# A change to a kernel

A Trainium2 kernel in raw Bass. Each change is traced through the code before it is run; then its result is given, and at the end why.

## The inputs

From the reference program:

~~~python
kernel_name = 'mk_gnn_ffn_d4_gnn_r32_7aec33'
~~~

The reference program's inputs, by name, type and shape:

~~~text
x: float32 [3125, 256]
src: int32 [53125]
dst: int32 [53125]
edge_attr_3: float32 [53125, 3]
edge_weight: float32 [53125]
L0_gnn_W_neigh: float32 [256, 256]
L0_gnn_W_self: float32 [256, 256]
L0_gnn_b_self: float32 [256]
L0_ffn_attention_mask: float32 [8, 1, 1, 128]
L0_ffn_wr: float32 [256, 1]
L0_ffn_br: float32 [1]
L0_ffn_w1: float32 [256, 1024]
L0_ffn_b1: float32 [1024]
L0_ffn_w2: float32 [1024, 256]
L0_ffn_b2: float32 [256]
L1_gnn_W: float32 [256, 256]
L1_gnn_a_src: float32 [8, 32]
L1_gnn_a_dst: float32 [8, 32]
L1_gnn_edge_W: float32 [256, 3]
L1_gnn_edge_b: float32 [256]
L1_gnn_bias: float32 [256]
L1_ffn_gate_w: float32 [256, 8]
L1_ffn_gate_b: float32 [8]
L1_ffn_w1: float32 [8, 256, 1024]
L1_ffn_b1: float32 [8, 1024]
L1_ffn_w2: float32 [8, 1024, 256]
L1_ffn_b2: float32 [8, 256]
L2_gnn_weight_l: float32 [256, 256]
L2_gnn_bias_l: float32 [256]
L2_gnn_weight_r: float32 [256, 256]
L2_gnn_bias_r: float32 [256]
L2_ffn_gamma: float32 [256]
L2_ffn_beta: float32 [256]
L2_ffn_Wr: float32 [256, 8]
L2_ffn_br: float32 [8]
L2_ffn_W1: float32 [8, 256, 512]
L2_ffn_b1: float32 [8, 512]
L2_ffn_W2: float32 [8, 512, 256]
L2_ffn_b2: float32 [8, 256]
L3_gnn_W1: float32 [256, 128]
L3_gnn_b1: float32 [128]
L3_gnn_W2: float32 [128, 256]
L3_gnn_b2: float32 [256]
L3_ffn_W1: float32 [256, 1024]
L3_ffn_b1: float32 [1024]
L3_ffn_Wg: float32 [1024, 8]
L3_ffn_bg: float32 [8]
L3_ffn_Wd: float32 [8, 1024, 256]
L3_ffn_bd: float32 [8, 256]
~~~

## The kernel

This version passes the check below. Parts that the changes do not touch are left out, as marked.

~~~python
import concourse.bass as bass
from concourse import mybir
from concourse.bass import ds
from contextlib import ExitStack
F32, I32, U32 = mybir.dt.float32, mybir.dt.int32, mybir.dt.uint32
ALU, ACT, AX = mybir.AluOpType, mybir.ActivationFunctionType, mybir.AxisListType
P = 128
NODES, D = 3125, 256
EDGES = 53125
NT = 26
ROWS = NT * P
FULL = NODES // P
# ... lines 13 to 19 left out
LN_FIRST = 12
BF16 = mybir.dt.bfloat16
ST = 25
SRC = ST * P
BANKS = 7
REGS = 32
CELLS = BANKS * 512
TC = ET // 4
WT = CELLS // P
class Core:
    pass
def tensors(nc, g, stack):
    def sb(name, shape, dt=F32):
        return stack.enter_context(nc.sbuf_tensor(g.tag + name, shape, dt))
    g.x = sb("x_nodes", [P, NT, D])
    g.xn = sb("xn_nodes", [P, NT, D])
    g.acc = sb("edge_sums", [P, NT, D])
    g.acct = sb("edge_sums_turned", [P, 2, ROWS])
    g.deg = sb("in_degree", [P, NT])
# ... lines 39 to 42 left out
    g.ident = sb("identity", [P, P])
    g.iota = sb("iota_row", [P, 2 * P])
    g.ones = sb("ones", [P, P])
    g.node_id = sb("node_id", [P, NT])
    g.eps = sb("eps", [P, 1])
    g.stats = sb("ln_stats", [P, NT, 6])
    g.mv = sb("ln_mean_var", [P, NT, 2])
    g.rstd = sb("ln_rstd", [P, NT])
    g.first_dst = sb("first_dst", [TC, 4])
# ... lines 52 to 57 left out
    g.ps = [stack.enter_context(nc.psum_tensor(f"bank{b}", [P, 512], F32)) for b in range(8)]
def load_graph(nc, g, a):
    with ExitStack() as stack:
        sem = lambda n: nc.alloc_semaphore(g.tag + n)
        x_cleared, x_loaded, idx_loaded = sem("x_cleared"), sem("x_loaded"), sem("idx_loaded")
        consts, ident0, win = sem("consts"), sem("ident_cleared"), sem("win_ready")
        win_sum, step = sem("win_sum"), sem("window_step")
        wi = stack.enter_context(nc.sbuf_tensor(g.tag + "window_tile", [1, ET], I32))
        df = stack.enter_context(nc.sbuf_tensor(g.tag + "dst_f", [P, ET], F32))
        block = stack.enter_context(nc.Block(g.tag + "load_graph"))
# ... lines 68 to 101 left out
        def _(pe):
            pe.wait_ge(win, 1)
            pe.wait_ge(consts, 7)
            nc.tensor.matmul(g.ps[0][:, 0:ET], g.ones[0:1, :], df[0:1, :], start=True, stop=True).then_inc(win_sum, 1)
# ... lines 106 to 119 left out
def layer_norm(nc, g, table, meanwhile=None):
    with ExitStack() as stack:
        sem = lambda n: nc.alloc_semaphore(g.tag + n)
        stat, aggr, root, inv, shifted, normed, scaled, stored = (sem("ln_" + n) for n in ("stat", "aggr", "root", "inv", "shifted", "normed", "scaled", "stored"))
        shift = stack.enter_context(nc.sbuf_tensor(g.tag + "ln_shift", [P, NT], F32))
        block = stack.enter_context(nc.Block(g.tag + "layer_norm"))
        halves, BY_ACT = ((0, LN_FIRST), (LN_FIRST, NT)), LN_FIRST + 4
        @block.vector
        def _(dve):
            def statistics(lo, hi):
                for t in range(lo, hi):
                    nc.vector.bn_stats(g.stats[:, t, :], g.x[:, t, :]).then_inc(stat, 1)
                dve.wait_ge(stat, hi)
                for t in range(lo, hi):
                    nc.vector.bn_aggr(g.mv[:, t, :], g.stats[:, t, :]).then_inc(aggr, 1)
# ... lines 135 to 150 left out
            def rooted(h):
                lo, hi = halves[h]
                act.wait_ge(aggr, hi)
                nc.scalar.activation(g.rstd[:, lo:hi], g.mv[:, lo:hi, 1], ACT.Sqrt, bias=g.eps[:, 0:1]).then_inc(root, 1)
            def normalize(lo, hi):
                for t in range(lo, hi):
                    nc.scalar.activation(g.xn[:, t, :], g.x[:, t, :], ACT.Identity, bias=shift[:, t:t + 1], scale=g.rstd[:, t:t + 1]).then_inc(scaled, 1)
# ... lines 158 to 189 left out
def turn_sums(nc, g, name, chunks, den_t=None, den=None):
    with ExitStack() as stack:
        turned, back = nc.alloc_semaphore(g.tag + name + "_turned"), [nc.alloc_semaphore(g.tag + name + f"_back{k}") for k in range(2)]
        block = stack.enter_context(nc.Block(g.tag + name + "_turn_sums"))
# ... lines 194 to 222 left out
def project(nc, g, name, weights, bias, width, stage, finish, chunks=2, meanwhile=None):
    K = len(weights)
    with ExitStack() as stack:
        sem = lambda n: nc.alloc_semaphore(g.tag + name + n)
        staged = [sem(f"_staged{k}") for k in range(K)]
        turned, lhs_ready, product, used = sem("_turned"), sem("_lhs_ready"), sem("_product"), sem("_used")
        rows = stack.enter_context(nc.sbuf_tensor(g.tag + name + "_rows", [P, 2, K, chunks * P], F32))
        lhs = stack.enter_context(nc.sbuf_tensor(g.tag + name + "_lhs", [P, 2, K * chunks * P], F32))
        block = stack.enter_context(nc.Block(g.tag + name))
# ... lines 232 to 237 left out
        def _(sp):
            if meanwhile is not None:
                meanwhile(sp)
        @block.gpsimd
        def _(pool):
            if any(who == "pool" for who, f in stage):
                with nc.gpsimd.Fori(0, NT // 2) as i:
                    for s in range(2):
                        staging(pool, "pool", 2 * i + s, s)
# ... lines 247 to 306 left out
        loaded = nc.alloc_semaphore(g.tag + name + "_loaded")
        block = stack.enter_context(nc.Block(g.tag + name + "_load"))
        @block.sync
        def _(sp):
            for dst, src in pairs:
                sp.dma_start(dst, src).then_inc(loaded, 16)
            sp.wait_ge(loaded, 16 * len(pairs))
def loads(nc, g, name, pairs):
    loaded = nc.alloc_semaphore(g.tag + name + "_loaded")
    def run(sp):
        for dst, src in pairs:
# ... lines 318 to 320 left out
def rows_in(w, c=P):
    return w.rearrange("(c p) n -> p c n", p=c)
def across(v):
    return v.rearrange("(o n) -> o n", o=1).to_broadcast([P, v.shape[0]])
def layer0_gnn(nc, g, a, table):
    with ExitStack() as stack:
        sb = lambda n, s: stack.enter_context(nc.sbuf_tensor(g.tag + n, s, F32))
        w_self, w_neigh, b_self, inv = sb("w_self", [P, 2, D]), sb("w_neigh", [P, 2, D]), sb("b_self", [1, D]), sb("inv_deg", [P, NT])
# ... lines 329 to 338 left out
        sem = lambda n: nc.alloc_semaphore(g.tag + "sum_" + n)
        sb = lambda n, s, d=F32: stack.enter_context(nc.sbuf_tensor(g.tag + "sum_" + n, s, d))
# ... lines 341 to 343 left out
        cleared, negated, far, hot, summed, added, rows_in_, row_key, stored, step, numbered, last_seen, lined, spread, ones_cast = (sem(n) for n in (
            "cleared", "negated", "far", "hot", "tile_summed", "tile_added", "rows_in", "row_key", "stored", "step", "numbered", "last_seen", "lined", "spread", "ones_cast"))
        matched, counted, turned, lifted, product, used, done = (sem(n) for n in (
            "matched", "counted", "turned", "lifted", "product", "used", "done"))
        zeros = sb("zeros", [P, SRC // 2])
        edge_w, left, addends = sb("edge_w", [P, ET]), sb("edge_w_left", [P, ET]), sb("addends", [P, ET, 4], BF16)
        rows, onehot, dist = sb("rows", [P, U, D]), sb("onehot", [P, 4, P]), sb("dist", [P, 2, P])
# ... lines 351 to 356 left out
        srcf, dstf, key, own, low, low_cell, high = (sb(n, [P, ET]) for n in ("srcf", "dstf", "key", "own", "low", "low_cell", "high"))
        high_i = sb("high_i", [P, ET], I32)
        xnt = g.acc[:, :, :].rearrange("p t d -> p (t d)").rearrange("p (c n) -> p c n", c=2)
        block = stack.enter_context(nc.Block(g.tag + "sum_edges"))
        SELF = 16
        sums = lambda t: g.ps[t % 4][:, 0:D]
# ... lines 363 to 418 left out
            def turn(n):
                if n >= 1:
                    pe.wait_ge(used, n)
                for c in range(2):
                    last = nc.tensor.transpose(g.ps[5][:, c * P:(c + 1) * P], g.xn[:, n, c * P:(c + 1) * P], g.ident[:, :])
                last.then_inc(turned, 1)
# ... lines 425 to 569 left out
        product, added = nc.alloc_semaphore(g.tag + "nb_product"), nc.alloc_semaphore(g.tag + "nb_added")
        block = stack.enter_context(nc.Block(g.tag + "neighbours"))
# ... lines 572 to 580 left out
        def _(dve):
            for t in range(NT):
                dve.wait_ge(product, t + 1)
                nc.vector.scalar_tensor_tensor(out=g.x[:, t, :], in0=g.ps[t % 8][:, 0:D], scalar=inv[:, t:t + 1], in1=g.x[:, t, :],
                                               op0=ALU.mult, op1=ALU.add).then_inc(added, 1)
            dve.wait_ge(added, NT)
def turn_nodes(nc, g, xnt):
    with ExitStack() as stack:
        turned, placed = nc.alloc_semaphore(g.tag + "turn_turned"), [nc.alloc_semaphore(g.tag + f"turn_placed{k}") for k in range(2)]
        block = stack.enter_context(nc.Block(g.tag + "turn_nodes"))
        placing = lambda t: (xnt[:, :, t * P:(t + 1) * P], g.ps[t % 4][:, 0:D].rearrange("p (c n) -> p c n", c=2))
        @block.tensor
        def _(pe):
            for t in range(NT):
                if t >= 4:
                    pe.wait_ge(placed[t % 2], (t - 4) // 2 + 1)
                nc.tensor.transpose(g.ps[t % 4][:, 0:P], g.xn[:, t, 0:P], g.ident[:, :])
                nc.tensor.transpose(g.ps[t % 4][:, P:D], g.xn[:, t, P:D], g.ident[:, :]).then_inc(turned, 1)
        @block.vector
        def _(dve):
            for t in range(0, NT, 2):
                dve.wait_ge(turned, t + 1)
                nc.vector.tensor_copy(*placing(t)).then_inc(placed[0], 1)
        @block.scalar
        def _(act):
            for t in range(1, NT, 2):
                act.wait_ge(turned, t + 1)
                nc.scalar.activation(*placing(t), ACT.Copy).then_inc(placed[1], 1)
# ... lines 609 to 616 left out
        sb = lambda n, s: stack.enter_context(nc.sbuf_tensor(g.tag + n, s, F32))
        wr, br = sb("wr_rows", [P, D]), sb("br", [P, 1])
        w1, b1, w2, b2 = sb("l0_w1", [P, 2, H0]), sb("l0_b1", [P, H0 // P]), sb("l0_w2", [P, H0 // P, D]), sb("l0_b2", [1, D])
# ... lines 620 to 631 left out
            before = s2.enter_context(nc.sbuf_tensor(g.tag + "before", [P, P], F32))
# ... lines 633 to 637 left out
            def _(pool):
                nc.gpsimd.affine_select(out=before[:, :], in_=g.ones[:, :], compare_op=ALU.is_gt, fill=0.0, base=0,
                                        pattern=[[-1, P]], channel_multiplier=1).then_inc(passed, 1)
                for t in range(0, NT):
                    nc.gpsimd.tensor_tensor(g.x[:, ds(t, 1), :], g.x[:, ds(t, 1), :], g.xn[:, ds(t, 1), :], ALU.add).then_inc(passed, 1)
                place_weights(nc, g, pool, 0, PLACED[0])
            @block.sync
            def _(sp):
                sp.wait_ge(copied, 1)
                sp.dma_start(scratch.rearrange("(t p) -> t p", p=P), score_rows[:, :]).then_inc(stored, 16)
                sp.wait_ge(stored, 16)
                sp.dma_start(srow[:, :], across(scratch)).then_inc(across_in, 16)
# ... lines 650 to 743 left out
        sb = lambda n, s, d=F32: stack.enter_context(nc.sbuf_tensor(g.tag + n, s, d))
        alpha, bias = sb("alpha", [P, ET, HEADS]), sb("bias", [P, D])
        dst = g.acc[:, :, :].rearrange("p t d -> p (t d)")[:, 0:CE + 2].bitcast(I32)
# ... lines 747 to 750 left out
    parts = nc.dram_tensor("attr_parts", (3, 3 * ET * P), BF16).ap()
    w_parts = nc.dram_tensor("edge_w_parts", (3, 4, D), BF16).ap()
    with ExitStack() as stack:
        sb = lambda n, s, d=F32: stack.enter_context(nc.sbuf_tensor(g.tag + n, s, d))
        hs, w_rows = sb("h_nodes", [P, NT, AW]), sb("edge_w_rows", [ENC, D], BF16)
# ... lines 756 to 761 left out
            stat, aggr, root, inv, shifted, by_dve, by_act = (sem(n) for n in ("stat", "aggr", "root", "inv", "shifted", "normed_dve", "normed_act"))
# ... lines 763 to 848 left out
                def rooted(h):
                    lo, hi = halves[h]
                    act.wait_ge(aggr, hi)
                    nc.scalar.activation(g.rstd[:, lo:hi], g.mv[:, lo:hi, 1], ACT.Sqrt, bias=g.eps[:, 0:1]).then_inc(root, 1)
                def normalize(lo, hi):
                    for t in range(lo, hi):
                        nc.scalar.activation(g.xn[:, t, :], g.x[:, t, :], ACT.Identity, bias=shift[:, t:t + 1], scale=g.rstd[:, t:t + 1]).then_inc(by_act, 1)
                def take(t):
                    act.wait_ge(turned, t + 1)
                    if t >= 4:
                        act.wait_ge(product, t - 3)
                    nc.scalar.activation(lhs[:, t % 4, :], g.ps[t % 2][:, 0:D], ACT.Copy).then_inc(lhs_ready, 1)
# ... lines 861 to 930 left out
        sem = lambda n: nc.alloc_semaphore(g.tag + "s_" + n)
# ... lines 932 to 934 left out
        hot, looked, encoded, relued, based, mixed, reduced = (sem(n) for n in (
            "hot", "looked_up", "encoded", "relued", "based", "mixed", "reduced"))
# ... lines 937 to 945 left out
        def _(pool):
            for t in range(ET):
                if t >= U and t % Q == 0:
                    pool.wait_ge(put[t // Q % PARTS], 16 * (t // U))
                nc.gpsimd.indirect_dma_start(rows[:, t % U, :], None, htable,
                                             bass.IndirectOffsetOnAxis(ap=g.srcc[:, t:t + 1].bitcast(U32), axis=0)).then_inc(gathered[t % U], 16)
# ... lines 952 to 997 left out
        def _(act):
            for t in range(ET):
                act.wait_ge(encoded, t + 1)
                if t >= 4:
                    act.wait_ge(mixed, t - 3)
                nc.scalar.activation(enc[:, t % 4, :], g.ps[t % 4][:, 0:D], ACT.Relu).then_inc(relued, 1)
# ... lines 1004 to 1059 left out
        def _(pool):
            nc.gpsimd.iota(dist[:, :], [[-1, P]], base=0, channel_multiplier=1).then_inc(diff, 1)
            place_weights(nc, g, pool, PLACED[0], PLACED[1])
# ... lines 1063 to 1199 left out
        def _(pool):
            nc.gpsimd.memset(no_edges[:, :], 0.0).then_inc(blank, 1)
            for t in range(ST):
                nc.gpsimd.tensor_tensor(g.x[:, t, :], g.x[:, t, :], bias[:, :], ALU.add).then_inc(biased, 1)
            place_weights(nc, g, pool, PLACED[1], ET)
# ... lines 1205 to 1294 left out
        def _(sp):
            sp.dma_start(table.rearrange("(t p) d -> p t d", p=P), src[:, :, :]).then_inc(table_stored, 16)
            sp.wait_ge(table_stored, 16)
# ... lines 1298 to 1464 left out
        def _(sp):
            for c, (lo, hi) in enumerate(chunks):
                for k in range(picks):
                    sp.dma_start(held[k][:, lo:hi, :], r.back[k * ROWS + lo * P:k * ROWS + hi * P, :].rearrange("(t p) d -> p t d", p=P)).then_inc(back_in[c], 16)
# ... lines 1469 to 1579 left out
            def normalize(lo, hi):
                for t in range(lo, hi):
                    nc.scalar.activation(out[:, t, :], g.x[:, t, :], ACT.Identity, bias=shift[:, t:t + 1], scale=scale2[:, t:t + 1]).then_inc(scaled, 1)
# ... lines 1583 to 1657 left out
def layer1_ffn(nc, g, a, table):
    with ExitStack() as stack:
# ... lines 1660 to 1668 left out
        with ExitStack() as s2:
            sem = lambda n: nc.alloc_semaphore(g.tag + "e_" + n)
            sb2 = lambda n, s: s2.enter_context(nc.sbuf_tensor(g.tag + "e_" + n, s, F32))
# ... lines 1672 to 1679 left out
            rows, xt, ht, y = sb2("rows", [P, 2, NR, D]), sb2("xt", [P, 2, SLOTS]), sb2("ht", [P, NF, SLOTS]), sb2("y", [P, 2, NR, D])
# ... lines 1681 to 1782 left out
            def _(pool):
                def take(e):
                    for n in range(NR):
                        take_rows(nc, r, table, rows[:, e % 2, n, :], e * NR + n).then_inc(taken[e % 2], 16)
# ... lines 1787 to 1803 left out
def layer2_ffn(nc, g, a, table):
    with ExitStack() as stack:
        sb = lambda n, s, d=F32: stack.enter_context(nc.sbuf_tensor(g.tag + n, s, d))
        r = new_route(nc, g, stack, "mo", 2, T2 * P)
        NC = H2 // P
        w1, w2 = sb("w1", [P, 2, E * H2]), sb("w2", [P, NC, E * D])
        flat = g.xn[:, :, :].rearrange("p t d -> p (t d)")
        b1, b2 = flat[:, 0:E * H2], flat[:, E * H2:E * (H2 + D)]
# ... lines 1812 to 1814 left out
        with ExitStack() as s2:
            sb2 = lambda n, s: s2.enter_context(nc.sbuf_tensor(g.tag + n, s, F32))
            gamma, beta, wr, br, logits = sb2("gamma", [P, D]), sb2("beta", [P, D]), sb2("wr", [P, 2, E]), sb2("br", [1, E]), sb2("logits", [P, NT, E])
            g_cols, b_cols = sb2("gamma_cols", [P, 2]), sb2("beta_cols", [P, 2])
            ready = nc.alloc_semaphore(g.tag + "mo_weights_loaded")
# ... lines 1820 to 1828 left out
        with ExitStack() as s2:
            sem = lambda n: nc.alloc_semaphore(g.tag + "e_" + n)
            IN, OUT = 8, 4
            loaded = [sem(f"loaded{s}") for s in range(IN)]
            stored = [sem(f"stored{s}") for s in range(OUT)]
            turned, xt_ready, hidden, biased, active, turned_h, ht_ready, product, copied = (sem(n) for n in (
                "turned", "xt_ready", "hidden", "biased", "active", "turned_h", "ht_ready", "product", "copied"))
            part = lambda k, lo, m, n: g.acct[:, k, lo:lo + m * n].rearrange("p (s n) -> p s n", s=m)
            rows, xt, h, ht, y = part(0, 0, IN, D), part(0, IN * D, 2, D), part(1, 0, 2, H2), part(1, 2 * H2, 2, H2), part(1, 4 * H2, OUT, D)
# ... lines 1838 to 1851 left out
            def _(pe):
                own = [nc.tensor.alloc_register(g.tag + f"owner{s}") for s in range(2)]
# ... lines 1854 to 1919 left out
            def _(dve):
                own = [nc.vector.alloc_register(g.tag + f"dve_owner{s}") for s in range(2)]
# ... lines 1922 to 1959 left out
def layer3_ffn(nc, g, a, table):
    NF = H3 // P
    with ExitStack() as stack:
        sb = lambda n, s, d=F32: stack.enter_context(nc.sbuf_tensor(g.tag + n, s, d))
        r = new_route(nc, g, stack, "top", 1, T3 * P)
        w1, b1, wd, bd = sb("w1", [P, 2, H3]), sb("b1", [P, NF]), sb("wd", [P, NF, E * D]), g.acc[:, :, :].rearrange("p t d -> p (t d)")[:, 0:E * D]
        with ExitStack() as s1:
# ... lines 1967 to 1970 left out
            with ExitStack() as s2:
                sem = lambda n: nc.alloc_semaphore(g.tag + "g_" + n)
                xnt = g.acct
                ht = s2.enter_context(nc.sbuf_tensor(g.tag + "g_ht", [P, NF, 2 * P], F32))
# ... lines 1975 to 1977 left out
                G = 2 * P
# ... lines 1979 to 1984 left out
                def _(pool):
                    nc.gpsimd.memset(zeros[:, :], 0.0).then_inc(blank, 1)
# ... lines 1987 to 2029 left out
        with ExitStack() as s2:
            sem = lambda n: nc.alloc_semaphore(g.tag + "e_" + n)
            sb2 = lambda n, s: s2.enter_context(nc.sbuf_tensor(g.tag + "e_" + n, s, F32))
            IN, OUT = 8, 4
            loaded, stored = [sem(f"loaded{s}") for s in range(IN)], [sem(f"stored{s}") for s in range(OUT)]
# ... lines 2035 to 2037 left out
            rows, y = g.acct[:, 0, 0:IN * D].rearrange("p (s d) -> p s d", d=D), g.acct[:, 1, 0:OUT * D].rearrange("p (s d) -> p s d", d=D)
            block = s2.enter_context(nc.Block(g.tag + "experts"))
            @block.tensor
            def _(pe):
                own = [nc.tensor.alloc_register(g.tag + f"owner{s}") for s in range(2)]
# ... lines 2043 to 2099 left out
            def _(dve):
                own = [nc.vector.alloc_register(g.tag + f"dve_owner{s}") for s in range(2)]
# ... lines 2102 to 2123 left out
def weighted_products(nc, g, a, table, bias):
    S, half, w = 6, SRC // 2, SRC // 8
    whole = NODES // P
    with ExitStack() as stack:
        sem = lambda n: nc.alloc_semaphore(g.tag + "b_" + n)
        sb = lambda n, s, d=F32: stack.enter_context(nc.sbuf_tensor(g.tag + "b_" + n, s, d))
        loaded = [sem(f"loaded{k}") for k in range(S)]
        stored, listed, fetched, used, done, lifted, numbered, biased = (sem(n) for n in (
# ... lines 2132 to 2136 left out
        rest = NODES - whole * P
        order = [(h, s) for h in range(2) for s in range(WT)]
        @block.sync
        def _(sp):
# ... lines 2141 to 2149 left out
            for i, (h, s) in enumerate(order):
                if i >= S:
                    sp.wait_ge(used, i - S + 1)
                sp.dma_start(weights[:, i % S, :], by_row[s * P:(s + 1) * P, h * half:(h + 1) * half]).then_inc(loaded[i % S], 16)
        @block.gpsimd
        def _(pool):
            nc.gpsimd.memset(idx[:, :, :], 0).then_inc(numbered, 1)
            pool.wait_ge(numbered, 1)
            nc.gpsimd.iota(idx[0:rest, 0, :], [[0, 2]], base=whole * P, channel_multiplier=1).then_inc(numbered, 1)
            pool.wait_ge(stored, 16)
            pool.wait_ge(listed, 16 * (WT - whole))
# ... lines 2161 to 2165 left out
        def _(pe):
            for i, (h, s) in enumerate(order):
                pe.wait_ge(loaded[i % S], 16 * (i // S + 1))
                if i == whole:
                    pe.wait_ge(fetched, 16 * (WT - whole))
                for c in range(2):
                    rows = g.xn[:, s, c * P:(c + 1) * P] if s < whole else extra[:, s - whole, c * P:(c + 1) * P]
# ... lines 2173 to 2180 left out
        def _(act):
            for h in range(2):
                for b in range(8):
# ... lines 2184 to 2187 left out
                    at = h * half + b % 4 * w
                    nc.scalar.activation(g.acct[:, b // 4, at:at + w], g.ps[b][:, 0:w], ACT.Copy).then_inc(lifted, 1)
        @block.vector
        def _(dve):
            nc.vector.tensor_tensor(bias[:, 0, :], bias[:, 0, :], bias[:, 1, :], ALU.add).then_inc(biased, 1)
            dve.wait_ge(biased, 1)
            nc.vector.tensor_tensor(g.x[:, 0:ST, :], g.x[:, 0:ST, :], bias[:, 0, :].unsqueeze(1).to_broadcast([P, ST, D]), ALU.add).then_inc(biased, 1)
            dve.wait_ge(biased, 2)
def layer2_sums(nc, g, wl, wr):
    with ExitStack() as stack:
        turned, placed, product, added = (nc.alloc_semaphore(g.tag + "o_" + n) for n in ("turned", "placed", "product", "added"))
# ... lines 2199 to 2202 left out
        def _(pe):
            def turn(t):
# ... lines 2205 to 2211 left out
            for t in range(ST):
                if t + AHEAD < ST:
                    turn(t + AHEAD)
                if t >= 4:
                    pe.wait_ge(added, t - 3)
                bank = g.ps[4 + t % 4][:, 0:D]
                for c in range(2):
                    nc.tensor.matmul(bank, g.acct[:, c, t * P:(t + 1) * P], wl[:, c, :], start=(c == 0), stop=False)
                pe.wait_ge(placed, t + 1)
                for c in range(2):
                    last = nc.tensor.matmul(bank, xnt[:, t % 4, c, :], wr[:, c, :], start=False, stop=(c == 1))
                last.then_inc(product, 1)
        @block.scalar
        def _(act):
            for t in range(ST):
                act.wait_ge(turned, t + 1)
                if t >= 4:
                    act.wait_ge(product, t - 3)
                nc.scalar.activation(xnt[:, t % 4, :, :], g.ps[t % 4][:, 0:D].rearrange("p (c n) -> p c n", c=2), ACT.Copy).then_inc(placed, 1)
        @block.vector
        def _(dve):
            for t in range(ST):
                dve.wait_ge(product, t + 1)
                nc.vector.tensor_tensor(g.x[:, t, :], g.x[:, t, :], g.ps[4 + t % 4][:, 0:D], ALU.add).then_inc(added, 1)
            dve.wait_ge(added, ST)
def layer2_gnn(nc, g, a, table):
    with ExitStack() as stack:
        sb = lambda n, s: stack.enter_context(nc.sbuf_tensor(g.tag + n, s, F32))
        wl, wr, bias = sb("wl", [P, 2, D]), sb("wr", [P, 2, D]), sb("bias", [P, 2, D])
        layer_norm(nc, g, None, loads(nc, g, "l2g", [(wl[:, :, :], rows_in(a.l2g_w_l)), (wr[:, :, :], rows_in(a.l2g_w_r)),
                                    (bias[:, 0, :], a.l2g_b_l.to_broadcast([P, D])), (bias[:, 1, :], a.l2g_b_r.to_broadcast([P, D]))]))
# ... lines 2243 to 2272 stand in the diff
        sb = lambda n, s, d=F32: stack.enter_context(nc.sbuf_tensor(g.tag + name + n, s, d))
        loaded = [sem(f"_loaded{k}") for k in range(S)]
        used, lifted, turned, cut, left, done, out_ready = (sem(n) for n in (
# ... lines 2276 to 2286 stand in the diff
                if s >= S:
                    sp.wait_ge(used, s - S + 1)
# ... lines 2289 to 2302 stand in the diff
                            nc.tensor.matmul(g.ps[t // 4][:, t % 4 * P:t % 4 * P + w], parts[:, k, t * P:(t + 1) * P], own[:, 0:w], start=False, stop=False)
            pe.wait_ge(lifted, 2)
# ... lines 2305 to 2312 stand in the diff
                else:
                    pe.wait_ge(left, 2)
                for b in range(BANKS):
                    for c in range(4):
                        last = nc.tensor.matmul(g.ps[b][:, 0:width(b)], extra_parts[:, k, c * C3:(c + 1) * C3], owners[:, c, b * 512:b * 512 + width(b)],
                                                start=(b == BANKS - 1 and k == 0 and c == 0), stop=(k == 2 and c == 3))
                    if k == 2:
                        last.then_inc(done, 1)
# ... lines 2321 to 2326 stand in the diff
            act.wait_ge(turned, 1)
            nc.scalar.activation(extra_parts[:, 0, :], g.ps[7][0:TC, :], ACT.Copy).then_inc(cut, 1)
            act.wait_ge(left, 1)
            nc.scalar.activation(extra_parts[:, 1, :], extra_rest[:, :], ACT.Copy).then_inc(cut, 1)
            for b in range(0, BANKS - 1, 2):
                act.wait_ge(done, b + 1)
# ... lines 2333 to 2344 stand in the diff
            dve.wait_ge(cut, 2)
            nc.vector.tensor_tensor(extra_parts[:, 2, :], extra_rest[:, :], extra_parts[:, 1, :], ALU.subtract).then_inc(left, 1)
            for b in range(1, BANKS - 1, 2):
                dve.wait_ge(done, b + 1)
# ... lines 2349 to 2432 stand in the diff
            @block.tensor
            def _(pe):
                for t in range(ST):
                    if t >= 8:
                        pe.wait_ge(placed, t - 7)
                    nc.tensor.matmul(g.ps[t % 8][:, 0:D], out[:, t * P:(t + 1) * P], w2[:, :], start=True, stop=True).then_inc(product, 1)
            @block.vector
            def _(dve):
                for t in range(ST):
                    dve.wait_ge(product, t + 1)
                    nc.vector.scalar_tensor_tensor(out=g.x[:, t, :], in0=g.ps[t % 8][:, 0:D], scalar=dinv[:, t:t + 1], in1=g.x[:, t, :],
                                                   op0=ALU.mult, op1=ALU.add).then_inc(placed, 1)
                dve.wait_ge(placed, ST)
def store_out(nc, g, src, out):
    with ExitStack() as stack:
        stored = nc.alloc_semaphore("out_stored")
        block = stack.enter_context(nc.Block("store_out"))
        @block.sync
        def _(sp):
            sp.dma_start(out[0:FULL * P, :].rearrange("(t p) d -> p t d", p=P), src[:, 0:FULL, :]).then_inc(stored, 16)
            sp.dma_start(out[FULL * P:NODES, :], src[0:REST, FULL, :]).then_inc(stored, 16)
            sp.wait_ge(stored, 32)
def build(nc, a, out, stages):
    g = Core()
    g.tag = ""
    with ExitStack() as stack:
        tensors(nc, g, stack)
        table = nc.dram_tensor("xn_rows", (ROWS, D), F32).ap()
        load_graph(nc, g, a)
        for s in stages:
            g.tag = s.__name__ + "_"
# ... lines 2464 to 2515 left out
~~~

## The check

Each version is built for the chip and then run in the instruction-level simulator with its race detector on. The run must end, and the outputs must be finite and agree with the reference within bounds. A version can fail by a data race, a semaphore race, a deadlock, NaN or inf, wrong values, a read of memory that it has not written, or a refusal by the build. The simulator fills memory that was never written with NaN and refuses most reads of bytes that still belong to an earlier tile.

## Change 1, to the kernel above

~~~diff
--- before.py
+++ after.py
@@ -2243,30 +2243,230 @@
         weighted_products(nc, g, a, table, bias)
         layer2_sums(nc, g, wl, wr)
 C3 = 128
-def split_rows(nc, g, name, rows, parts):
-    with ExitStack() as stack:
-        cut, left = nc.alloc_semaphore(g.tag + name + "_cut"), nc.alloc_semaphore(g.tag + name + "_left")
-        rest = stack.enter_context(nc.sbuf_tensor(g.tag + name + "_rest", [P, ST // 5, 5 * C3], F32))
-        block = stack.enter_context(nc.Block(g.tag + name))
-        N, n = ST // 5, 5 * C3
-        at = lambda k, c: parts[:, k, c * n:(c + 1) * n]
-        @block.scalar
-        def _(act):
-            for c in range(N):
-                nc.scalar.activation(at(0, c), rows[:, c * n:(c + 1) * n], ACT.Copy).then_inc(cut, 1)
-            for c in range(N):
-                act.wait_ge(left, c + 1)
-                nc.scalar.activation(at(1, c), rest[:, c, :], ACT.Copy).then_inc(cut, 1)
-        @block.vector
-        def _(dve):
-            for c in range(N):
-                dve.wait_ge(cut, c + 1)
-                nc.vector.tensor_tensor(rest[:, c, :], rows[:, c * n:(c + 1) * n], at(0, c), ALU.subtract).then_inc(left, 1)
-            for c in range(N):
-                dve.wait_ge(cut, N + c + 1)
-                nc.vector.tensor_tensor(at(2, c), rest[:, c, :], at(1, c), ALU.subtract).then_inc(left, 1)
-            dve.wait_ge(left, 2 * N)
-def count_products(nc, g, name, parts, owners, out, own=None, ready=None, before=None, beside=None):
+def cut_high(nc, parts, values, lo, hi):
+    return nc.scalar.activation(parts[:, 0, lo:hi], values[:, lo:hi], ACT.Copy)
+def cut_middle(nc, parts, rest, lo, hi):
+    return nc.scalar.activation(parts[:, 1, lo:hi], rest, ACT.Copy)
+def leave_rest(nc, parts, values, rest, lo, hi):
+    return nc.vector.tensor_tensor(rest, values[:, lo:hi], parts[:, 0, lo:hi], ALU.subtract)
+def cut_low(nc, parts, rest, lo, hi):
+    return nc.vector.tensor_tensor(parts[:, 2, lo:hi], rest, parts[:, 1, lo:hi], ALU.subtract)
+class Front:
+    def __init__(self, nc, g, a, stack, k):
+        sem = lambda n: nc.alloc_semaphore(g.tag + "front_" + n)
+        sb = lambda n, s, d=F32: stack.enter_context(nc.sbuf_tensor(g.tag + "front_" + n, s, d))
+        self.nc, self.g, self.a, self.k = nc, g, a, k
+        (self.loaded, self.stat, self.aggr, self.root, self.inv, self.shifted, self.by_act, self.by_dve, self.turned, self.lhs_ready, self.product,
+         self.evicted, self.high, self.middle, self.rested, self.low, self.listed, self.rooted, self.degrees, self.own_ready, self.owned, self.offset, self.biased) = (sem(n) for n in (
+            "loaded", "stat", "aggr", "root", "inv", "shifted", "by_act", "by_dve", "turned", "lhs_ready", "product",
+            "evicted", "high", "middle", "rested", "low", "listed", "rooted", "degrees", "own_ready", "owned", "offset", "biased"))
+        self.lhs, self.rest = (v.rearrange("p (s d) -> p s d", s=n) for v, n in ((k.out[:, 0:4 * D], 4), (k.out[:, 4 * D:4 * D + 10 * C3], 2)))
+        self.shift_ln = sb("ln_shift", [P, NT])
+        self.halves, self.BY_ACT = ((0, LN_FIRST), (LN_FIRST, ST)), LN_FIRST + 4
+        self.chunks = [(5 * c * C3, 5 * (c + 1) * C3) for c in range(ST // 5)]
+        self.owners_ready, self.owners_count = self.owned, 4
+    def sync(self, sp):
+        k, a = self.k, self.a
+        for dst, src in ((k.w1[:, :, :], rows_in(a.l3g_w1)), (k.w2[:, :], a.l3g_w2), (k.b1[:, :], across(a.l3g_b1)), (k.b2[:, :], a.l3g_b2.to_broadcast([P, D]))):
+            sp.dma_start(dst, src).then_inc(self.loaded, 16)
+    def gpsimd(self, pool):
+        nc, g, k = self.nc, self.g, self.k
+        nc.gpsimd.iota(k.nodes, [[1, SRC]], base=0, channel_multiplier=0, allow_small_or_imprecise_dtypes=True).then_inc(self.listed, 1)
+        pool.wait_ge(self.loaded, 64)
+        pool.wait_ge(self.by_act, self.BY_ACT)
+        pool.wait_ge(self.by_dve, ST - self.BY_ACT)
+        for t in range(ST):
+            nc.gpsimd.tensor_tensor(g.x[:, t, :], g.x[:, t, :], k.b2[:, :], ALU.add).then_inc(self.biased, 1)
+        pool.wait_ge(self.biased, ST)
+    def tensor(self, pe):
+        nc, g = self.nc, self.g
+        def turn(t):
+            if t < self.BY_ACT:
+                pe.wait_ge(self.by_act, t + 1)
+            else:
+                pe.wait_ge(self.by_dve, t - self.BY_ACT + 1)
+            if t >= 2:
+                pe.wait_ge(self.lhs_ready, t - 1)
+            for c in range(2):
+                last = nc.tensor.transpose(g.ps[t % 2][:, c * P:(c + 1) * P], g.xn[:, t, c * P:(c + 1) * P], g.ident[:, :])
+            last.then_inc(self.turned, 1)
+        def multiply(t):
+            if t == 0:
+                pe.wait_ge(self.loaded, 64)
+            if t >= 3:
+                pe.wait_ge(self.evicted, t - 2)
+            pe.wait_ge(self.lhs_ready, t + 1)
+            for c in range(2):
+                last = nc.tensor.matmul(g.ps[2 + t % 3][:, 0:C3], self.lhs[:, t % 4, c * P:(c + 1) * P], self.k.w1[:, c, :], start=(c == 0), stop=(c == 1))
+            last.then_inc(self.product, 1)
+        turn(0)
+        for t in range(ST):
+            if t + 1 < ST:
+                turn(t + 1)
+            multiply(t)
+        pe.wait_ge(self.evicted, ST)
+    def parts_ready(self, pe, s):
+        if s % 5 == 0:
+            pe.wait_ge(self.low, s // 5 + 1)
+    def scalar(self, act):
+        nc, g = self.nc, self.g
+        def rooted(h):
+            lo, hi = self.halves[h]
+            act.wait_ge(self.aggr, hi)
+            nc.scalar.activation(g.rstd[:, lo:hi], g.mv[:, lo:hi, 1], ACT.Sqrt, bias=g.eps[:, 0:1]).then_inc(self.root, 1)
+        def normalize(lo, hi):
+            for t in range(lo, hi):
+                nc.scalar.activation(g.xn[:, t, :], g.x[:, t, :], ACT.Identity, bias=self.shift_ln[:, t:t + 1], scale=g.rstd[:, t:t + 1]).then_inc(self.by_act, 1)
+        def take(t):
+            act.wait_ge(self.turned, t + 1)
+            if t >= 4:
+                act.wait_ge(self.product, t - 3)
+            nc.scalar.activation(self.lhs[:, t % 4, :], g.ps[t % 2][:, 0:D], ACT.Copy).then_inc(self.lhs_ready, 1)
+        def high(c):
+            act.wait_ge(self.evicted, 5 * c + 5)
+            cut_high(nc, self.k.parts, self.k.hs, *self.chunks[c]).then_inc(self.high, 1)
+        def middle(c):
+            act.wait_ge(self.rested, c + 1)
+            cut_middle(nc, self.k.parts, self.rest[:, c % 2, :], *self.chunks[c]).then_inc(self.middle, 1)
+        nc.scalar.activation(self.k.dinv[:, :], g.deg[:, :], ACT.Sqrt, bias=g.ones[:, 0:1]).then_inc(self.rooted, 1)
+        rooted(0)
+        act.wait_ge(self.shifted, 1)
+        normalize(0, 4)
+        for t in range(4):
+            normalize(t + 4, t + 5)
+            take(t)
+        normalize(8, LN_FIRST)
+        rooted(1)
+        act.wait_ge(self.shifted, 2)
+        normalize(LN_FIRST, self.BY_ACT)
+        for t in range(4, ST):
+            take(t)
+            if t >= 7 and t % 5 == 2:
+                high(t // 5 - 1)
+            if t >= 9 and t % 5 == 4:
+                middle(t // 5 - 1)
+        high(ST // 5 - 1)
+        middle(ST // 5 - 1)
+    def vector(self, dve):
+        nc, g, k = self.nc, self.g, self.k
+        def statistics(lo, hi):
+            for t in range(lo, hi):
+                nc.vector.bn_stats(g.stats[:, t, :], g.x[:, t, :]).then_inc(self.stat, 1)
+            dve.wait_ge(self.stat, hi)
+            for t in range(lo, hi):
+                nc.vector.bn_aggr(g.mv[:, t, :], g.stats[:, t, :]).then_inc(self.aggr, 1)
+        def invert(h):
+            lo, hi = self.halves[h]
+            dve.wait_ge(self.root, h + 1)
+            nc.vector.reciprocal(g.rstd[:, lo:hi], g.rstd[:, lo:hi]).then_inc(self.inv, 1)
+            dve.wait_ge(self.inv, h + 1)
+            nc.vector.scalar_tensor_tensor(out=self.shift_ln[:, lo:hi], in0=g.mv[:, lo:hi, 0], scalar=-1.0, in1=g.rstd[:, lo:hi],
+                                           op0=ALU.mult, op1=ALU.mult).then_inc(self.shifted, 1)
+        def rest(c):
+            if c >= 2:
+                dve.wait_ge(self.low, c - 1)
+            dve.wait_ge(self.high, c + 1)
+            leave_rest(nc, k.parts, k.hs, self.rest[:, c % 2, :], *self.chunks[c]).then_inc(self.rested, 1)
+        def low(c):
+            dve.wait_ge(self.middle, c + 1)
+            cut_low(nc, k.parts, self.rest[:, c % 2, :], *self.chunks[c]).then_inc(self.low, 1)
+        statistics(0, LN_FIRST)
+        invert(0)
+        dve.wait_ge(self.rooted, 1)
+        nc.vector.reciprocal(k.dinv[:, :], k.dinv[:, :]).then_inc(self.degrees, 1)
+        statistics(LN_FIRST, ST)
+        invert(1)
+        for t in range(self.BY_ACT, ST):
+            nc.vector.tensor_scalar(g.xn[:, t, :], g.x[:, t, :], g.mv[:, t, 0:1], g.rstd[:, t:t + 1],
+                                    ALU.subtract, ALU.mult).then_inc(self.by_dve, 1)
+        dve.wait_ge(self.degrees, 1)
+        nc.vector.tensor_tensor(k.dinv2[:, :], k.dinv[:, :], k.dinv[:, :], ALU.mult).then_inc(self.degrees, 1)
+        nc.vector.tensor_copy(k.own[:, :], g.ident[:, :]).then_inc(self.own_ready, 1)
+        for t in range(ST):
+            dve.wait_ge(self.product, t + 1)
+            nc.vector.tensor_scalar(k.hs[:, t * C3:(t + 1) * C3], g.ps[2 + t % 3][:, 0:C3], k.dinv[:, t:t + 1], None, ALU.mult).then_inc(self.evicted, 1)
+            if t >= 8 and t % 5 == 3:
+                rest(t // 5 - 1)
+            if t >= 11 and t % 5 == 1:
+                low(t // 5 - 2)
+        low(ST // 5 - 2)
+        rest(ST // 5 - 1)
+        low(ST // 5 - 1)
+        dve.wait_ge(self.listed, 1)
+        for c in range(4):
+            nc.vector.tensor_scalar(k.owners[:, c, :], k.nodes[0:TC, :], g.first_dst[:, c:c + 1], None, ALU.is_equal).then_inc(self.owned, 1)
+        dve.wait_ge(self.loaded, 64)
+        nc.vector.tensor_tensor(k.shift.rearrange("p (t d) -> p t d", d=C3), k.b1[:, :].unsqueeze(1).to_broadcast([P, ST, C3]),
+                                k.dinv[:, 0:ST].unsqueeze(2).to_broadcast([P, ST, C3]), ALU.mult).then_inc(self.offset, 1)
+        dve.wait_ge(self.own_ready, 1)
+        dve.wait_ge(self.degrees, 2)
+        dve.wait_ge(self.offset, 1)
+class Middle:
+    def __init__(self, nc, g, stack, k):
+        sem = lambda n: nc.alloc_semaphore(g.tag + "mid_" + n)
+        self.nc, self.g, self.k = nc, g, k
+        self.turned, self.added, self.scaled, self.shifted, self.relued, self.high, self.rested, self.middle, self.low = (sem(n) for n in (
+            "turned", "added", "scaled", "shifted", "relued", "high", "rested", "middle", "low"))
+        self.rest = k.out[:, 0:8 * C3].rearrange("p (s d) -> p s d", s=2)
+        self.span = lambda b: (4 * b * C3, min(4 * b + 4, ST) * C3)
+        self.owners_ready, self.owners_count = None, 0
+    def sync(self, sp):
+        pass
+    def gpsimd(self, pool):
+        pass
+    def tensor(self, pe):
+        nc, g = self.nc, self.g
+        for t in range(ST):
+            last = nc.tensor.transpose(g.ps[t // 4][:, t % 4 * P:(t % 4 + 1) * P], self.k.out[:, t * P:(t + 1) * P], g.ident[:, :])
+            if t % 4 == 3 or t == ST - 1:
+                last.then_inc(self.turned, 1)
+        pe.wait_ge(self.added, BANKS)
+    def parts_ready(self, pe, s):
+        if s % 4 == 0:
+            pe.wait_ge(self.low, s // 4 + 1)
+    def scalar(self, act):
+        nc, hs, parts = self.nc, self.k.hs, self.k.parts
+        def relu(b):
+            lo, hi = self.span(b)
+            act.wait_ge(self.shifted, b + 1)
+            nc.scalar.activation(hs[:, lo:hi], hs[:, lo:hi], ACT.Relu).then_inc(self.relued, 1)
+            act.wait_ge(self.relued, b + 1)
+            cut_high(nc, parts, hs, lo, hi).then_inc(self.high, 1)
+        def middle(b):
+            lo, hi = self.span(b)
+            act.wait_ge(self.rested, b + 1)
+            cut_middle(nc, parts, self.rest[:, b % 2, 0:hi - lo], lo, hi).then_inc(self.middle, 1)
+        relu(0)
+        for b in range(BANKS):
+            middle(b)
+            if b + 1 < BANKS:
+                relu(b + 1)
+    def vector(self, dve):
+        nc, g, hs, parts = self.nc, self.g, self.k.hs, self.k.parts
+        for b in range(BANKS):
+            lo, hi = self.span(b)
+            dve.wait_ge(self.turned, b + 1)
+            nc.vector.tensor_tensor(hs[:, lo:hi], hs[:, lo:hi], g.ps[b][:, 0:hi - lo], ALU.add).then_inc(self.added, 1)
+        def shift(b):
+            lo, hi = self.span(b)
+            n, v = (hi - lo) // C3, hs[:, lo:hi].rearrange("p (t d) -> p t d", d=C3)
+            dve.wait_ge(self.added, b + 1)
+            nc.vector.tensor_tensor(v, v, self.k.dinv2[:, 4 * b:4 * b + n].unsqueeze(2).to_broadcast([P, n, C3]), ALU.mult).then_inc(self.scaled, 1)
+            dve.wait_ge(self.scaled, b + 1)
+            nc.vector.tensor_tensor(hs[:, lo:hi], hs[:, lo:hi], self.k.shift[:, lo:hi], ALU.add).then_inc(self.shifted, 1)
+        shift(0)
+        for b in range(BANKS):
+            lo, hi = self.span(b)
+            r = self.rest[:, b % 2, 0:hi - lo]
+            if b >= 2:
+                dve.wait_ge(self.low, b - 1)
+            dve.wait_ge(self.high, b + 1)
+            leave_rest(nc, parts, hs, r, lo, hi).then_inc(self.rested, 1)
+            if b + 1 < BANKS:
+                shift(b + 1)
+            dve.wait_ge(self.middle, b + 1)
+            cut_low(nc, parts, r, lo, hi).then_inc(self.low, 1)
+def count_products(nc, g, name, lead, parts, owners, out, own=None):
     S = 5
     with ExitStack() as stack:
         sem = lambda n: nc.alloc_semaphore(g.tag + name + n)
@@ -2276,11 +2476,13 @@
             "_used", "_lifted", "_turned", "_cut", "_left", "_done", "_out_ready"))
         counts, extra = sb("_counts", [P, S, CELLS], BF16), sb("_extra", [P, ET])
         extra_parts, extra_rest = sb("_extra_parts", [TC, 3, 4 * C3], BF16), g.xn[0:TC, 0:2, :].rearrange("p t d -> p (t d)")
+        lead = lead(stack)
         block = stack.enter_context(nc.Block(g.tag + name))
         tail = 512 * (BANKS - 1)
         width = lambda b: 512 if b < BANKS - 1 else NODES - tail
         @block.sync
         def _(sp):
+            lead.sync(sp)
             sp.wait_ge(g.counts_in[0], 16 * 32 * (ET // 64 + 1))
             sp.wait_ge(g.counts_in[1], 16 * 32 * (ET // 64))
             for s in range(ST):
@@ -2289,14 +2491,16 @@
                 sp.dma_start(counts[:, s % S, :], g.counts[s * P * CELLS:(s + 1) * P * CELLS, :].rearrange("(p n) o -> p (n o)", p=P)).then_inc(loaded[s % S], 16)
         @block.tensor
         def _(pe):
+            lead.tensor(pe)
             for s in range(ST):
                 pe.wait_ge(loaded[s % S], 16 * (s // S + 1))
+                lead.parts_ready(pe, s)
                 for k in range(3):
                     for b in range(BANKS):
                         last = nc.tensor.matmul(g.ps[b][:, :], parts[:, k, s * P:(s + 1) * P], counts[:, s % S, b * 512:(b + 1) * 512],
                                                 start=(s == 0 and k == 0), stop=(s == ST - 1 and k == 2 and b == BANKS - 1))
                 last.then_inc(used, 1)
-                if own is not None and s == 0:
+                if own is not None and s == ST - 2:
                     for t in range(ST):
                         w = min(P, NODES - t * P)
                         for k in range(3):
@@ -2305,8 +2509,8 @@
             for c in range(4):
                 last = nc.tensor.transpose(g.ps[7][0:TC, c * P:(c + 1) * P], extra[:, c * TC:(c + 1) * TC], g.ident[:, :])
             last.then_inc(turned, 1)
-            if ready is not None:
-                pe.wait_ge(ready, 4)
+            if lead.owners_ready is not None:
+                pe.wait_ge(lead.owners_ready, lead.owners_count)
             for k in range(3):
                 if k < 2:
                     pe.wait_ge(cut, k + 1)
@@ -2321,6 +2525,7 @@
         @block.scalar
         def _(act):
             first = NODES - tail
+            lead.scalar(act)
             act.wait_ge(used, ST)
             nc.scalar.activation(extra[:, :].rearrange("p (c k) -> p k c", c=4), g.ps[BANKS - 1][:, first:first + ET].rearrange("p (k c) -> p k c", c=4), ACT.Copy).then_inc(lifted, 1)
             nc.scalar.activation(out[:, tail:SRC], g.ps[BANKS - 1][:, 0:SRC - tail], ACT.Copy).then_inc(lifted, 1)
@@ -2333,12 +2538,10 @@
                 nc.scalar.activation(out[:, b * 512:(b + 1) * 512], g.ps[b][:, :], ACT.Copy).then_inc(out_ready, 1)
         @block.gpsimd
         def _(pool):
-            if beside is not None:
-                beside(pool)
+            lead.gpsimd(pool)
         @block.vector
         def _(dve):
-            if before is not None:
-                before(dve)
+            lead.vector(dve)
             dve.wait_ge(turned, 1)
             dve.wait_ge(cut, 1)
             nc.vector.tensor_tensor(extra_rest[:, :], g.ps[7][0:TC, :], extra_parts[:, 0, :], ALU.subtract).then_inc(left, 1)
@@ -2349,84 +2552,19 @@
                 nc.vector.tensor_copy(out[:, b * 512:(b + 1) * 512], g.ps[b][:, :]).then_inc(out_ready, 1)
             dve.wait_ge(done, BANKS)
             nc.vector.tensor_tensor(out[:, tail:NODES], out[:, tail:NODES], g.ps[BANKS - 1][:, 0:NODES - tail], ALU.add).then_inc(out_ready, 1)
-def hidden_rows(nc, g, out, hs, dinv2, shift):
-    with ExitStack() as stack:
-        sem = lambda n: nc.alloc_semaphore(g.tag + "mid_" + n)
-        turned, added, scaled, shifted, relued = (sem(n) for n in ("turned", "added", "scaled", "shifted", "relued"))
-        block = stack.enter_context(nc.Block(g.tag + "hidden_rows"))
-        span = lambda b: (4 * b * C3, min(4 * b + 4, ST) * C3)
-        @block.tensor
-        def _(pe):
-            for t in range(ST):
-                last = nc.tensor.transpose(g.ps[t // 4][:, t % 4 * P:(t % 4 + 1) * P], out[:, t * P:(t + 1) * P], g.ident[:, :])
-                if t % 4 == 3 or t == ST - 1:
-                    last.then_inc(turned, 1)
-        @block.scalar
-        def _(act):
-            for b in range(BANKS):
-                lo, hi = span(b)
-                act.wait_ge(shifted, b + 1)
-                nc.scalar.activation(hs[:, lo:hi], hs[:, lo:hi], ACT.Relu).then_inc(relued, 1)
-            act.wait_ge(relued, BANKS)
-        @block.vector
-        def _(dve):
-            for b in range(BANKS):
-                lo, hi = span(b)
-                n, v = (hi - lo) // C3, hs[:, lo:hi]
-                dve.wait_ge(turned, b + 1)
-                nc.vector.tensor_tensor(v, v, g.ps[b][:, 0:hi - lo], ALU.add).then_inc(added, 1)
-                dve.wait_ge(added, b + 1)
-                per_node = dinv2[:, 4 * b:4 * b + n].unsqueeze(2).to_broadcast([P, n, C3])
-                nc.vector.tensor_tensor(v.rearrange("p (t d) -> p t d", d=C3), v.rearrange("p (t d) -> p t d", d=C3), per_node, ALU.mult).then_inc(scaled, 1)
-                dve.wait_ge(scaled, b + 1)
-                nc.vector.tensor_tensor(v, v, shift[:, lo:hi], ALU.add).then_inc(shifted, 1)
 def layer3_gnn(nc, g, a, table):
     with ExitStack() as stack:
         sb = lambda n, s, d=F32: stack.enter_context(nc.sbuf_tensor(g.tag + n, s, d))
-        w1, w2, b1, b2 = sb("w1", [P, 2, C3]), sb("w2", [P, D]), sb("b1", [P, C3]), sb("b2", [P, D])
-        dinv, dinv2, own = sb("dinv", [P, NT]), sb("dinv2", [P, NT]), sb("own", [P, P], BF16)
-        owners, parts = sb("owners", [TC, 4, SRC], BF16), sb("parts", [P, 3, ST * C3], BF16)
-        nodes, hs = g.acct[:, 0, 0:SRC], g.acct[:, 1, :]
+        k = Core()
+        k.w1, k.w2, k.b1, k.b2 = sb("w1", [P, 2, C3]), sb("w2", [P, D]), sb("b1", [P, C3]), sb("b2", [P, D])
+        k.dinv, k.dinv2, k.own = sb("dinv", [P, NT]), sb("dinv2", [P, NT]), sb("own", [P, P], BF16)
+        k.owners, k.parts = sb("owners", [TC, 4, SRC], BF16), sb("parts", [P, 3, ST * C3], BF16)
+        k.nodes, k.hs = g.acct[:, 0, 0:SRC], g.acct[:, 1, :]
         sums = g.acc[:, :, :].rearrange("p t d -> p (t d)")
-        out, shift = sums[:, 0:SRC], sums[:, ROWS:ROWS + SRC]
-        layer_norm(nc, g, None, loads(nc, g, "l3g", [(w1[:, :, :], rows_in(a.l3g_w1)), (w2[:, :], a.l3g_w2), (b1[:, :], across(a.l3g_b1)), (b2[:, :], a.l3g_b2.to_broadcast([P, D]))]))
-        with ExitStack() as s2:
-            step, rooted, listed = nc.alloc_semaphore(g.tag + "dinv_step"), nc.alloc_semaphore(g.tag + "dinv_rooted"), nc.alloc_semaphore(g.tag + "dinv_listed")
-            block = s2.enter_context(nc.Block(g.tag + "dinv"))
-            @block.gpsimd
-            def _(pool):
-                nc.gpsimd.iota(nodes, [[1, SRC]], base=0, channel_multiplier=0, allow_small_or_imprecise_dtypes=True).then_inc(listed, 1)
-                pool.wait_ge(listed, 1)
-            @block.scalar
-            def _(act):
-                nc.scalar.activation(dinv[:, :], g.deg[:, :], ACT.Sqrt, bias=g.ones[:, 0:1]).then_inc(rooted, 1)
-            @block.vector
-            def _(dve):
-                nc.vector.tensor_copy(own[:, :], g.ident[:, :]).then_inc(step, 1)
-                dve.wait_ge(rooted, 1)
-                nc.vector.reciprocal(dinv[:, :], dinv[:, :]).then_inc(step, 1)
-                dve.wait_ge(step, 2)
-                nc.vector.tensor_tensor(dinv2[:, :], dinv[:, :], dinv[:, :], ALU.mult).then_inc(step, 1)
-                dve.wait_ge(step, 3)
-        project(nc, g, "gcn1", [w1], None, C3,
-                [("pool", lambda out, t: nc.gpsimd.tensor_copy(out, g.xn[:, ds(t, 1), :]))],
-                lambda dve, bank, t, s: nc.vector.tensor_scalar(hs[:, ds(t * C3, C3)], bank, dinv[:, ds(t, 1)], None, ALU.mult))
-        split_rows(nc, g, "split1", hs, parts)
-        ready, biased = nc.alloc_semaphore(g.tag + "owners_ready"), nc.alloc_semaphore(g.tag + "biased")
-        def before(dve):
-            for c in range(4):
-                nc.vector.tensor_scalar(owners[:, c, :], nodes[0:TC, :], g.first_dst[:, c:c + 1], None, ALU.is_equal).then_inc(ready, 1)
-            nc.vector.tensor_tensor(shift.rearrange("p (t d) -> p t d", d=C3), b1[:, :].unsqueeze(1).to_broadcast([P, ST, C3]),
-                                    dinv[:, 0:ST].unsqueeze(2).to_broadcast([P, ST, C3]), ALU.mult).then_inc(ready, 1)
-            dve.wait_ge(ready, 5)
-        def beside(pool):
-            for t in range(ST):
-                nc.gpsimd.tensor_tensor(g.x[:, t, :], g.x[:, t, :], b2[:, :], ALU.add).then_inc(biased, 1)
-            pool.wait_ge(biased, ST)
-        count_products(nc, g, "gcn_sum1", parts, owners, out, ready=ready, before=before, beside=beside)
-        hidden_rows(nc, g, out, hs, dinv2, shift)
-        split_rows(nc, g, "split2", hs, parts)
-        count_products(nc, g, "gcn_sum2", parts, owners, out, own=own)
+        k.out, k.shift = sums[:, 0:SRC], sums[:, ROWS:ROWS + SRC]
+        w2, dinv, out = k.w2, k.dinv, k.out
+        count_products(nc, g, "gcn_sum1", lambda stack: Front(nc, g, a, stack, k), k.parts, k.owners, k.out)
+        count_products(nc, g, "gcn_sum2", lambda stack: Middle(nc, g, stack, k), k.parts, k.owners, k.out, own=k.own)
         with ExitStack() as s2:
             product, placed = nc.alloc_semaphore(g.tag + "end_product"), nc.alloc_semaphore(g.tag + "end_placed")
             block = s2.enter_context(nc.Block(g.tag + "gcn_end"))
~~~

### Trace

1. The diff in order:
- `split_rows` goes. `cut_high`, `cut_middle`, `leave_rest` and `cut_low` arrive; they touch `parts`, `hs` and a `rest` buffer.
- `Front` holds layer norm, the w1 projection, cutting, owners and shift in one lead. It uses banks 0-4, `g.xn`, `g.x`, `k.out`, `k.hs` and 23 semaphores.
- `Middle` holds transposes, add, scale, shift, relu and cutting. It uses banks 0-6, `k.out`, `k.hs`, `k.parts` and 9 semaphores.
- `count_products` takes `lead`, calls its five engine methods, and adds `parts_ready(pe, s)` per row tile.
- The `own` products move from `s == 0` to `s == ST - 2`.
- `hidden_rows` goes, and `layer3_gnn` is rewired through `k`.

2. Names and space. `Front` unpacks 23 names from 23 strings, and `Middle` 9 from 9. `lhs` is `k.out[:, 0:1024]` as 4 slots. `rest` is `k.out[:, 1024:2304]` as 2 slots of 640. Both lie inside 3200 columns and do not overlap. The only new SBUF is `ln_shift`, 26*4 = 104 bytes beside `counts`, so growth is small. Semaphores go from 8+1+3+5+4+2+5 = 28 to 32; how the builder recycles them is not printed.

3. Can the Front norm race? `halves` are (0,12) and (12,25). ACT's `rooted(1)` waits for `aggr` 25. DVE's `invert` waits `root`, then `inv`, then signals `shifted`. ACT normalizes 4 + 4 + 4 + 4 = 16 tiles, which is `BY_ACT`, and DVE does the other 9. PE's `turn(t)` waits `by_act` t+1 below 16 and `by_dve` t-15 after. Pool changes `g.x` only after `by_act` 16 and `by_dve` 9, when every statistic and normalization has read it; `loaded` 64 covers `b2`. All of these are ordered.

4. Are Front's banks and slots reused safely? `turn(2)` writes bank 0 after `lhs_ready` 1, so take(0) is done. `multiply(3)` writes bank 2 after `evicted` 1. `take(4)` overwrites lhs slot 0 after `product` 1. At t=24, `multiply` waits `evicted` 22, the eviction of tile 21 from the same bank. Before the count products PE waits `evicted` 25, and `lhs_ready` 25 was waited in `multiply(24)`, so banks 0-4 are free. The DVE evictions read `k.dinv` after `wait_ge(self.degrees, 1)`.

5. Can Front's interleaving deadlock? ACT runs high(0) after take(7), needing `evicted` 5, and middle(0) after take(9), needing `rested` 1. DVE gives that after evicting tile 8, which needs `turn(9)` and lhs 9; both precede middle(0). DVE's low(0) comes after evicting tile 11, and that needs take(11), which follows middle(0). Middle trip: middle(1) after take(14) needs rest(1) at tile 13, whose PE work needs only take(13). Last: middle(3) after take(24) needs rest(3) at tile 23; then low(3), high(4), rest(4), middle(4), low(4) alternate properly. rest(2) needs `low` 1 and rest(4) needs `low` 3, both issued earlier. No cycle.

6. Does PE read Front's parts too soon? Chunks hold 5 tiles. s=0 waits `low` 1, s=5 waits 2, s=20 waits 5. `low(c)` waits `middle` c+1, which follows the high cut, so all three parts of tiles 5c to 5c+4 are written. The call has `own=None`, so tile s is the only one read. Closed for Front.

7. Owners and shift. DVE waits `listed` 1 before reading `k.nodes`; PE waits `owned` 4 before using `owners`. `shift` waits `loaded` 64 and DVE ends by waiting `offset`. The removed `ready` and `before` waits are thereby replaced.

8. Middle's arithmetic. PE transposes tiles into banks 0-6, with `turned` at t=3, 7, ..., 23, 24, giving 7 signals. DVE adds all seven banks into `hs`, and PE waits `added` 7 before overwriting them. `rest` aliases `k.out[:, 0:1024]`, yet its first write follows the DVE wait on `turned` 7, so all transposes have read `out`. `shift(b)` waits `added` and `scaled`; relu waits `shifted`; the high cut waits `relued`. Rest slot b%2 is reused after `low` b-1. ACT's order middle(b), relu(b+1) meets DVE's order rest(b), shift(b+1), low(b) without a cycle.

9. Does PE read Middle's parts too soon? Spans hold 4 tiles: b=5 covers tiles 20-23, and b=6 covers tile 24 alone. `if s % 4 == 0: pe.wait_ge(self.low, s // 4 + 1)` gives `low` 1 at s=0, 6 at s=20 and 7 at s=24. For each ordinary product this covers tile s.

10. The `own` products need more than tile s. With `own=k.own`, `if own is not None and s == ST - 2` fires at s=23. The body runs `for t in range(ST)` and reads `parts[:, k, t * P:(t + 1) * P]`, up to t=24, columns 3072:3200. At s=23 the strongest `low` wait passed by PE is 6, from s=20. Tile 24 is written by `cut_high`, `cut_middle` and `cut_low` of b=6, and only `low` 7 announces the last. That wait occurs at s=24, after the own loop in PE order.

11. Could another wait carry that order? At s=23 PE waits `loaded[3]` at 16*5 = 80. That DMA waits `used` 19, PE's own count. `added` 7 precedes every cut. `low` 6 is raised by cut_low(5), which waited `middle` 6; ACT issues relu(6) and cut_high(6) after middle(5), and DVE issues rest(6) after low(5). None of the b=6 cuts lies behind `low` 6. Sync, Pool and the block's start carry nothing from them. The accesses are therefore unordered: ACT and DVE write `parts` tile 24 while PE may read it.

12. Would it show as NaN or wrong values instead? `parts` still holds tile 24 from the first call, so an early read is finite. In time, PE has about 23 tiles of 21 matmuls of 512 columns before the read, so the cuts have probably ended and the numbers may be right. A detector judging by semaphore order still sees no edge.

13. Final writes. ACT overwrites `out` after `used` 25, which follows `low` 7, so `rest` is no longer read. `extra_rest` in `g.xn` is written after the transposes of `extra`, later than Front's xn reads. The moved own products still follow the start at s=0, which clears the bits, and precede the last stop.

14. Weighing: Front closes throughout. The missing order between the b=6 cuts and the own products at s=23 exists on every schedule, though timing hides its effect. The forecast is a data race on `parts` tile 24; the remaining doubt is a detector that credits the higher `low` value observed at run time.

Verdict before the run: it fails with a data race (chance of passing: 20 in 100).

### Result

The version failed with a data race.

~~~text
RaceCondition: Single-core race (core 0)
READ(layer3_gnn_parts) without proper synchronization with prior op WRITE(layer3_gnn_parts) which is Activation instruction #2753, but this READ is only synchronized with Activation instructions through #2751.
Prior Instruction I-54643 : ACT Activation wait:S[layer3_gnn_mid_relued]>=7 out=[dt.bfloat16@layer3_gnn_parts_set+3072:[[9600, 128], [1, 128]]] in=[dt.float32@edge_sums_turned_set+6400:[[6656, 128], [1, 128]], 0, 1, 0] func=ActivationFunctionType.Copy  update:S[layer3_gnn_mid_high]++1
Current Instruction I-54484 :  PE Matmult out=[dt.float32@bank6_set:[[512, 128], [1, 53]]] in=[dt.bfloat16@layer3_gnn_own_set:[[128, 128], [1, 53]], dt.bfloat16@layer3_gnn_parts_set+3072:[[9600, 128], [1, 128]]] start_tensor_calc=False stop_tensor_calc=False tile_size=(128, 128) tile_position=(0, 0) 
~~~

## Trying a fix

Steps 10 and 11 already found this fault. ACT #2753 is `cut_high` of b=6, waiting for `relued` 7 and writing `parts` from column 3072. PE's own product of tile 24, width 53, reads it while ordered only through #2751, `cut_middle` of b=5. PE needs `low` 7 before the own loop.

~~~diff
--- before.py
+++ after.py
@@ -2502,4 +2502,5 @@
                 last.then_inc(used, 1)
                 if own is not None and s == ST - 2:
+                    lead.parts_ready(pe, ST - 1)
                     for t in range(ST):
                         w = min(P, NODES - t * P)
~~~

`parts_ready(pe, 24)` waits for `low` 7, which follows `middle` 7 and so all three cuts of tile 24; lower tiles follow too. Those cuts need `turned` 7 and no `used`, so PE's wait closes no cycle. The repeated wait at s=24 is harmless, and no flag or increment moves. Front passes `own=None` and never reaches the line. What remains is a second fault in the large rewrite, hidden until now or resting on left-out lines. Chance of passing: 88 in 100.

The patched version passed the check.

The run confirms that the wait for `low` 7 removes the reported race and that no second fault stops the check; the patched version was not run on a chip. It cures the fault and keeps the own products after s=23. What it gives up is a possible overlap: the own products of tiles 0 to 23 also wait, though the missing order concerned tile 24. A wait inside the loop, just before tile 24, would order the same read, since `low` 6 already covers tiles 0 to 23; that version was not run.

## Why change 1 failed

The deciding rule is in the Trainium skill's architecture page: engines run in parallel and synchronise only through semaphores, and unsynchronised access to the same memory is a real hazard. Before the change, `split_rows` ended with `dve.wait_ge(left, 2 * N)` in an earlier block, so even own products at s=0 found every cut finished. A chip could read the finite tile 24 left by the first call. Only timing would keep it from doing so, and no chip run tested that.

The trace in hindsight. The forecast was right. Step 10 decided it, by setting the read of all 25 tiles against the last passed wait, and step 11 excluded the other carriers of the order. Step 12 counts loosely in "about 23 tiles of 21 matmuls": the own loop follows the products of s=23, so 24 tiles precede it. What PE has after the `low` 6 wait is tiles 20 to 23, or 84 products, and then 72 own products for tiles 0 to 23. Its view that the numbers may still be right was not tested. On the doubt in step 14, the report credits ACT only through #2751, which is what the wait for `low` 6 carries; the value that `low` had reached at that moment is not printed. The patched version passed with the own loop left at s=23, so its place was no fault once the wait stood before it.

To carry over. When a whole-block barrier becomes per-chunk waits, check each reader that loops over all chunks: each of its reads must stand after a wait that covers the chunk it reads, not merely after the wait for the tile in hand in the surrounding loop.
